# A change to a kernel

A Trainium2 kernel in raw Bass. Each change is traced through the code before it is run; then its result is given, and at the end why.

## The inputs

From the reference program:

~~~python
kernel_name = 'mk_adaln_d1_jaxref_r4_69b49a'
~~~

The reference program's inputs, by name, type and shape:

~~~text
L0_attn_out: float32 [4, 2048, 256]
L0_attn_Ww: float32 [256, 256]
L0_attn_Wr: float32 [256, 256]
L0_attn_decay: float32 [4]
L0_attn_log_alpha: float32 [4]
L0_ffn_w1_w: float32 [1024, 256]
L0_ffn_w1_s: float32 [1024]
L0_ffn_w2_w: float32 [1024, 256]
L0_ffn_w2_s: float32 [1024]
L0_ffn_h1_w: float32 [1024, 1024]
L0_ffn_h1_s: float32 [1024]
L0_ffn_h2_w: float32 [1024, 1024]
L0_ffn_h2_s: float32 [1024]
L0_ffn_w3_w: float32 [256, 1024]
L0_ffn_w3_s: float32 [256]
L0_c: float32 [4, 256]
L0_wmod: float32 [256, 1536]
~~~

## The kernel

This version passes the check below. Parts that the changes do not touch are left out, as marked.

~~~python
from contextlib import ExitStack
import numpy as np
import concourse.bass as bass
from concourse import mybir
F32 = mybir.dt.float32
F32R = mybir.dt.float32r
I32 = mybir.dt.int32
U16 = mybir.dt.uint16
ACT = mybir.ActivationFunctionType
ALU = mybir.AluOpType
AX = mybir.AxisListType
P = 128
B, T, D = 4, 2048, 256
H, DH, C = 4, 64, 64
HID = 1024
KT = D // P
HK = HID // P
NB = B // 2
NP = NB * (H // 2)
STEPS = T // C
TOK = NB * P
HB = C // 2
SB = 8
FS = SB - 1
FS_ROWS = {1: (7, 6), 2: (5, 4), 3: (3, 2, 1)}
# ... lines 26 to 31 stand in the diff
BLK_H2 = BLK_H1 + HK * HK
BLK_W3 = BLK_H2 + HK * HK
BLOCKS = BLK_W3 + HK * KT
SLOT = 8
SLOTS = BLOCKS // SLOT
UNIT_SLOTS = 2
CO_E, CO_DIST, CO_ID = 0, 1, 2
# ... lines 39 to 72 left out
def adaln_block(nc, x, wts, wv, wr, wmod, cT, scales, s3, decay, const, out):
    with ExitStack() as ctx:
        def sb(name, shape, dt=F32, c=ctx):
            return c.enter_context(nc.sbuf_tensor(name, [P] + list(shape), dt))
        def sem(name):
            return ctx.enter_context(nc.semaphore(name))
        def sems(name, n):
            return [sem(f"{name}{i}") for i in range(n)]
        main(nc, ctx, sb, sem, sems, x, wts, wv, wr, wmod, cT, scales, s3, decay, const, out)
def main(nc, ctx, sb, sem, sems, x, wts, wv, wr, wmod, cT, scales, s3, decay, const, out):
    pow_dram = nc.dram_tensor("decay_powers", (H, P), F32, kind="Internal").ap()
    duo = [ctx.enter_context(nc.psum_tensor(f"duo{i}", [P, 2, 512], F32)) for i in range(2)]
    solo = [ctx.enter_context(nc.psum_tensor(f"solo{i}", [P, 512], F32)) for i in range(2)]
    mlp = [ctx.enter_context(nc.psum_tensor(f"mlp{i}", [P, 512], F32)) for i in range(2)]
# ... lines 87 to 89 left out
    wv_sb = sb("wv_sb", [KT, D])
# ... lines 91 to 104 left out
    state = sb("state", [NP, 2, DH])
    rT = [sb(f"rT{i}", [NP, 2, C + 1]) for i in range(2)]
# ... lines 107 to 133 left out
    x_in, x_next = sem("x_in"), sem("x_next")
    decay_in, first_in, const_in, c_in, small_in = sem("decay_in"), sem("first_in"), sem("const_in"), sem("c_in"), sem("small_in")
    wmod_in, hi_in = sems("wmod_in", 2), sems("hi_in", SLOTS // UNIT_SLOTS)
    exp_ready, gamma_ready, pow_ready = sem("exp_ready"), sem("gamma_ready"), sem("pow_ready")
    pow_turned, pow_row, pow_out, pow_in, pow_full = sem("pow_turned"), sem("pow_row"), sem("pow_out"), sem("pow_in"), sem("pow_full")
    gate_done, gates_wide = sem("gate_done"), sem("gates_wide")
    rounded, checked, flag_col, flag_row, flag_set = sems("rounded", 2), sem("checked"), sem("flag_col"), sem("flag_row"), sem("flag_set")
    spread_done, mod_full, gates_spread, col_full = (sem(k) for k in (
        "spread_done", "mod_full", "gates_spread", "col_full"))
    shift_ready, gates_ready, cols_ready, near_tables, tables_ready, heads_ready, wr_ready = (sem(k) for k in (
        "shift_ready", "gates_ready", "cols_ready", "near_tables", "tables_ready", "heads_ready", "wr_ready"))
    pool_done, cleared, warm_set = sem("pool_done"), sem("cleared"), sem("warm_set")
    ident = con[:, CO_ID:CO_ID + P]
    st1 = sb("st1", [NB, 6])
    mv1 = sb("mv1", [NB, 2])
    ve1 = sb("ve1", [NB])
    rstd1 = sb("rstd1", [NB])
    h = sb("h", [NB, D])
    r = sb("r", [NB, D])
    ss = sb("ss", [NB * H])
# ... lines 154 to 166 stand in the diff
    sub_term = sb("sub_term", [2 * NP, SB])
    step_and_inv = sb("step_and_inv", [2, 2 * NP, HB])
    step_n, first_inv_t = (step_and_inv[:, i] for i in range(2))
    inv = sb("inv", [2 * NP, HB])
    diag = sb("diag", [2 * NP, C])
# ... lines 172 to 177 left out
    x1 = [sb(f"x1_{i}", [NB, D]) for i in range(2)]
# ... lines 179 to 182 left out
    xn2 = sb("xn2", [NB, D])
# ... lines 184 to 186 left out
    y = sb("y", [NB, D])
    unused = sb("unused", [1])
    w_full = sb("w_full", [SLOT, P])
    ln1_stats, ln1_mv, ln1_ve, ln1_rstd = sem("ln1_stats"), sem("ln1_mv"), sem("ln1_ve"), sem("ln1_rstd")
    h_mid, h_ready, sq_ready, ss_ready = sem("h_mid"), sem("h_ready"), sem("sq_ready"), sem("ss_ready")
    ss_floor, rinv_ready, r_ready, gah_ready, base_ready = (sem(k) for k in (
        "ss_floor", "rinv_ready", "r_ready", "gah_ready", "base_ready"))
# ... lines 194 to 199 stand in the diff
    low_ready, rows_ready, term_ready, sub_ready = sem("low_ready"), sem("rows_ready"), sem("term_ready"), sem("sub_ready")
    inv_ready, inv_t_ready, inv_moved, diag_ready = sem("inv_ready"), sem("inv_t_ready"), sem("inv_moved"), sem("diag_ready")
    step_full, step_ready, square_turned, square_ready = (sem(k) for k in (
        "step_full", "step_ready", "square_turned", "square_ready"))
    first_full, first_ready, rest_full = sem("first_full"), sem("first_ready"), sem("rest_full")
    mi_full, mi_ready, own_full, own_ready = sem("mi_full"), sem("mi_ready"), sem("own_full"), sem("own_ready")
    pred_full, inter_full, u_ready, vn_full, vn_ready, ds_full, state_ready = (sem(k) for k in (
        "pred_full", "inter_full", "u_ready", "vn_full", "vn_ready", "ds_full", "state_ready"))
    state_decayed = sem("state_decayed")
    o_state_ready, oT_ready, ao_full, ao_scaled, x1_ready = sem("o_state_ready"), sem("oT_ready"), sem("ao_full"), sem("ao_scaled"), sem("x1_ready")
    ln2_stats, ln2_mv, ln2_ve, ln2_rstd, xn2_ready = (sem(k) for k in (
        "ln2_stats", "ln2_mv", "ln2_ve", "ln2_rstd", "xn2_ready"))
    h2T_full, h2_ready, xh_ready, xl_ready = sem("h2T_full"), sem("h2_ready"), sem("xh_ready"), sem("xl_ready")
    l_full, l_act, l_ready = sems("l_full", 3), sems("l_act", 3), sems("l_ready", 3)
    prod_ready, l1_hi = sem("prod_ready"), sem("l1_hi")
    y_full, y_mid, y_ready = sems("y_full", NB), sems("y_mid", NB), sem("y_ready")
    y_out = sem("y_out")
    y_last = sems("y_last", NB)
    w_in = sem("w_in")
    y_half = sems("y_half", NB)
    layers = [(name, m, 0) for name in ("l1", "l2", "l3") for m in range(HK)]
    late = [("l3", m, 0) for m in range(HK)]
    def listed(first, columns, between):
        items = list(first)
# ... lines 224 to 246 stand in the diff
        ("intra", 0), ("fs", 0), ("fs", 1), ("fs", 2), ("fs", 3), ("expand", 0), ("far", 0), ("stats", 0, 1), ("check", 2), ("n", 1),
        ("warm", WARM_LINK), ("n", 2), ("warm", WARM_LINK), ("n", 3), ("heads", 1), ("warm", WARM_LINK), ("norm", 0, 1), ("round", 0), ("square", 0, 1), ("length", 0, 1),
        ("solve", 0), ("check", 3), ("unit", 0, 1), ("wr", 0), ("keys", 0), ("solve", 1), ("start", 0, 1), ("check", 4), ("round", 1), ("residual", 0), ("state", 0),
        ("gram", 1, 1), ("rg", 0, 1), ("intra", 0, 1), ("check", 5), ("fs", 0, 1), ("attn_out", 0), ("values", 0, 1), ("pred", 0, 1), ("warm_end", WARM_FLAG))]
    opening = [(*item, 0) for item in (
        ("norm2", 0), ("turn", 0), ("fs", 1), ("flag", 0), ("u", 0), ("flag", 1), ("ln2", 0), ("ln2", 1), ("parts", 0), ("residual", 0),
        ("round", 2), ("silu", 0))]
    second = listed([], layers[:2 * HK], {
        ("l1", 0): [("fs", 2, 0)],
        ("l1", 2): [("fs", 3, 0)],
        ("l1", 4): [("expand", 0, 0), ("far", 0, 0)],
        ("l1", 7): [("n", 1, 0), ("stats", 0, 1)],
        ("l2", 0): [("round", 3, 0), ("n", 2, 0), ("norm", 0, 1)],
# ... lines 260 to 265 left out
        ("l2", 7): [("round", 10, 0), ("values", 0, 1), ("norm2", 0, 1), ("gram", 0, 1), ("intra", 0, 1), ("residual", 0, 1)],
    })
    third = listed([], late + layers[:2 * HK], {
        ("l3", 0): [("round", 11, 0), ("fs", 0, 0)],
        ("l3", 1): [("round", 12, 0), ("pred", 0, 0), ("turn", 0, 0), ("u", 0, 0), ("fs", 1, 0)],
        ("l3", 2): [("round", 13, 0), ("fs", 2, 0)],
        ("l3", 3): [("fs", 3, 0)],
        ("l3", 4): [("ln2", 0, 0), ("expand", 0, 0), ("stats", 0, 1)],
        ("l3", 5): [("ln2", 1, 0)],
        ("l3", 6): [("n", 1, 0), ("far", 0, 0), ("norm", 0, 1), ("residual", 0, 1), ("square", 0, 1)],
        ("l3", 7): [("parts", 0, 0), ("silu", 0, 0), ("length", 0, 1), ("n", 2, 0), ("y", 0, 0), ("unit", 0, 1), ("y", 1, 0), ("n", 3, 0)],
        ("l1", 0): [("start", 0, 1)],
        ("l1", 2): [("gram", 0, 1), ("intra", 0, 1)],
# ... lines 279 to 288 stand in the diff
        return words.bitcast(U16).rearrange("p (n two) -> p two n", two=2)[:, 0, :]
    def walk(part, n, g, items):
        for name, k, ahead in items:
            a = n + ahead
            if isinstance(n, int):
                if (name, k, ahead) in late or name == "y":
                    happens = 2 <= n <= STEPS + 1
                elif name in ("l1", "l2", "norm2", "turn", "ln2", "parts", "silu"):
                    happens = 1 <= n <= STEPS
                else:
                    happens = a < STEPS
# ... lines 300 to 304 left out
    def begun(n, items):
        if items is mixed:
            return min(n + 2, STEPS) if isinstance(n, int) else n + 2
        return 3 if items is third else n + 1
# ... lines 309 to 311 left out
    def run(eng, step):
        step(1, 1, second)
        step(2, 0, third)
        passes = (STEPS - 5) // PASS
        with nc.Fori(0, passes, engines=(eng.engine,), hint_back_edge=True) as i:
            for j in range(PASS):
                step(PASS * i + 3 + j, (3 + j) % 2, mixed)
        for n in range(3 + PASS * passes, STEPS + 2):
            step(n, n % 2, mixed)
    def after(eng, semaphore, value):
        if not isinstance(value, int) or value > 0:
            eng.wait_ge(semaphore, value)
# ... lines 324 to 329 stand in the diff
        return y if second_one(a) else xin
    def h_of(a):
        return x1[1] if second_one(a) else h
    def turned_h(a):
        return mlp[0][:] if second_one(a) else duo[0][:, 0, :]
# ... lines 335 to 337 left out
        bank = mlp[e] if second_one(a) else duo[1][:, e, :]
        return bank[:, 0:NP * (C + 1)].rearrange("p (q n) -> p q n", n=C + 1)
    gated = [mlp[0], mlp[1], solo[0]]
    def nth(n, k):
        return HK * n - (HK - 1 - k)
# ... lines 343 to 350 left out
    unit = {key[:2]: u for u, key in enumerate(layers)} | {("y", b): 3 * HK + 2 * b for b in range(NB)}
    def units_done(m, u):
        return UNITS * m - (UNITS - 1 - u)
    def store_last(eng, c):
        for b in range(NB):
            eng.wait_ge(y_last[b], 1)
            eng.dma_start(tokens(out, c, STEPS - 1)[:, b:b + 1, :], y[half(c), b:b + 1, :]).then_inc(y_out, 16)
    with nc.Block() as block:
        @block.sync
        def _(sp):
# ... lines 361 to 364 left out
            def load_layers(m):
                for k in range(HK):
                    if k == 0:
                        after(sp, y_full[NB - 1], m - 1)
                    else:
                        sp.wait_ge(l_full[0], nth(m, k - 1))
                    load([(KT * i, w + KT * k, KT) for i, w in enumerate((BLK_W1, BLK_W2))])
                for k in range(HK):
                    if k == 0:
                        sp.wait_ge(l_full[0], nth(m, HK - 1))
                    else:
                        sp.wait_ge(l_full[1], nth(m, k - 1))
                    load([(0, BLK_H1 + HK * k, HK)])
            def load_late(m):
                for k in range(HK):
                    if k == 0:
                        sp.wait_ge(l_full[1], nth(m, HK - 1))
                    else:
                        sp.wait_ge(l_full[2], nth(m, k - 1))
                    load([(0, BLK_H2 + HK * k, HK)])
            def load_last(m):
                for k in range(NB):
                    if k == 0:
                        sp.wait_ge(l_full[2], nth(m, HK - 1))
# ... lines 389 to 393 left out
            def program(general):
                run(sp, lambda *args: step(general, *args))
# ... lines 396 to 401 left out
                sp.wait_ge(keys_in, 64 * (n + 1))
                for c in range(2):
                    sp.dma_start(last[C * c:C * c + 1], r[C * c + C - 1:C * c + C]).then_inc(last_in, 16)
            def move_inverse(a):
# ... lines 406 to 411 stand in the diff
            def attention(a, p):
                sp.wait_ge(base_ready, a + 1)
                if not isinstance(a, int) or a + 1 < STEPS:
                    load_tokens(a + 1)
                sp.wait_ge(r_ready, a + 1)
                keys(p)
# ... lines 418 to 429 stand in the diff
                        move_inverse(n + 1)
                    if not whole and n == STEPS + 1:
                        store_last(sp, 0)
                    else:
                        sp.wait_ge(y_ready, n - 1)
                        for c in range(2):
                            sp.dma_start(tokens(out, c, n - 2), y[half(c)]).then_inc(y_out, 16)
                if general and (whole or n <= STEPS):
# ... lines 438 to 443 stand in the diff
            sp.dma_start(con[:, CO_FIRST:CO_N], const[:, CO_FIRST:CO_N]).then_inc(const_in, 16)
            sp.wait_ge(wmod_in[1], 16)
            for i in range(SLOTS // UNIT_SLOTS):
                if i >= 2:
# ... lines 448 to 455 left out
                if i == 4:
                    sp.wait_ge(cleared, 1)
                    sp.wait_ge(r_ready, 1)
# ... lines 459 to 463 left out
            sp.wait_ge(r_ready, 2)
# ... lines 465 to 472 left out
            sp.wait_ge(y_out, 32 * (STEPS + 1))
        @block.gpsimd
        def _(pool):
            def rsqrt(dst, src, done):
                pool.tensor_tensor(dst[:], src[:], minus_half[:, 0:src.shape[1]], ALU.pow).then_inc(done, 1)
            def stats(a):
                pool.wait_ge(ln1_ve, a + 1)
                rsqrt(rstd1, ve1, ln1_rstd)
            def length(a):
# ... lines 482 to 487 left out
            def step(n, g, items):
                def part(name, k, a, p):
                    now = a + 1
                    if name == "round":
                        for u in ROUNDS_POOL.get(k, ()):
                            slot = slice(SLOT * u, SLOT * (u + 1))
                            pool.wait_ge(checked, u // UNIT_SLOTS + 1)
                            pool.tensor_copy(w_hi[:, slot, :], w_raw[:, slot, :]).then_inc(rounded[1], 1)
# ... lines 496 to 501 left out
                    if name == "residual":
                        if items is alone:
                            pool.wait_ge(gates_ready, NB)
                        if items is alone:
                            pool.wait_ge(r_ready, 2)
                        if items is opening:
                            pool.wait_ge(xl_ready, n)
                        pool.wait_ge(h_ready, now)
# ... lines 510 to 513 left out
                    if name == "rg":
                        if items is alone:
                            pool.wait_ge(heads_ready, 1)
                        pool.wait_ge(rT_ready, now)
                        pool.tensor_tensor(rg[:].rearrange("p (b q) c n -> p b (q c) n", b=NB),
                                           rT[p][:].rearrange("p (b q) c n -> p b (q c) n", b=NB)[:, :, :, 1:C + 1],
                                           head_decay[:].rearrange("p q c n -> p (q c) n").unsqueeze(1).to_broadcast([P, NB, H, C]),
                                           ALU.mult).then_inc(rg_ready, 1)
# ... lines 522 to 529 left out
                    if name == "l1":
                        pool.wait_ge(l1_hi, nth(n, k))
# ... lines 532 to 570 left out
        def _(act):
            def block_diagonal(a):
# ... lines 573 to 577 left out
                ins.then_inc(diag_ready, 1)
            def new_values(a):
                act.wait_ge(vn_full, a + 1)
                act.copy(vn[:].rearrange("p q e n -> p (q e n)"), solo[1][:]).then_inc(vn_ready, 1)
            def step(n, g, items):
                def part(name, k, a, p):
# ... lines 584 to 590 left out
                    if name == "round":
                        for u in ROUNDS_ACT.get(k, ()):
                            slot = slice(SLOT * u, SLOT * (u + 1))
                            act.wait_ge(checked, u // UNIT_SLOTS + 1)
                            act.copy(w_hi[:, slot, :], w_raw[:, slot, :]).then_inc(rounded[0], 1)
                    if name == "spread":
                        act.wait_ge(gate_done, 5)
                        act.copy(gate_cols[:].rearrange("p g k b n -> p (g k b) n"),
                                 gate_col[:].rearrange("p g k b -> p (g k b)").unsqueeze(2).to_broadcast([P, 2 * KT * B, C])).then_inc(gates_wide, 1)
                    if name == "gates":
                        for b in range(NB):
                            act.wait_ge(gates_spread, b + 1)
                            act.copy(mods[:, b, 2:4, :], mlp[b][:].rearrange("p (k d) -> p k d", k=2)).then_inc(gates_ready, 1)
                        act.wait_ge(cols_ready, 1)
# ... lines 605 to 611 stand in the diff
                    if name == "gram":
                        act.wait_ge(gram_full, now)
                        after(act, far_ready, a)
                        for e in range(2):
                            act.copy(gram[:, e], grams(a, e)[:, :, 0:C]).then_inc(gram_ready[e], 1)
                    if name == "n" and k == 3:
                        block_diagonal(a)
                    if name == "lead" or name == "solve" and k == 0:
                        act.wait_ge(own_full, now)
                        act.copy(vn[:].rearrange("p q e n -> p (q e n)"), solo[1][:]).then_inc(own_ready, 1)
                        act.wait_ge(mi_full, now)
                        act.activation(mi[:].rearrange("p k n -> p (k n)"), duo[0][:, 1, 2 * NP * HB:4 * NP * HB], ACT.Copy, scale=-1.0).then_inc(mi_ready, 1)
                    if name == "old":
                        act.wait_ge(inter_full, a)
                        act.copy(o_state[:].rearrange("p (b q) n -> p b (q n)", b=NB), duo[1][:, :, NP * DH:2 * NP * DH]).then_inc(o_state_ready, 1)
# ... lines 627 to 639 left out
                    if name == "l1":
                        act.wait_ge(l_full[0], nth(n, k))
                        if k >= 2:
                            act.wait_ge(prod_ready, nth(n, k - 2))
                        act.activation(gate[k % 2][:], gated[k % 3][:, 0:TOK], ACT.Silu,
                                       scale=scale_sb[:, 0, k:k + 1]).then_inc(l_act[0], 1)
                        for j in ([k - 1] if k > 0 else []) + ([k] if k == HK - 1 else []):
                            act.wait_ge(prod_ready, nth(n, j))
                            act.copy(act_hi[0][:, j, :], full[j % 3][:]).then_inc(l1_hi, 1)
                    if name in ("l2", "l3"):
                        layer, m = (1 if name == "l2" else 2), of_step(name, k, n)
                        act.wait_ge(l_full[layer], nth(m, k))
                        if k >= 2:
                            act.wait_ge(l_ready[layer], nth(m, k - 2))
                        else:
                            act.wait_ge(l_ready[layer - 1], nth(m, HK - 2 + k))
                        s = scale_sb[:, layer + 1, k:k + 1]
                        act.activation(full[k % 2][:], mlp[k % 2][:, 0:TOK], ACT.Gelu, scale=s)
                        act.activation(act_hi[layer % 2][:, k, :], mlp[k % 2][:, 0:TOK], ACT.Gelu, scale=s).then_inc(l_act[layer], 1)
                walk(part, n, g, items)
            act.dma_start(cT_sb[:], cT).then_inc(c_in, 16)
            act.dma_start(wmod_sb[:, :, 0:2 * D], wmod[:, :, 0:2 * D]).then_inc(wmod_in[0], 16)
# ... lines 662 to 665 left out
            act.dma_start(wmod_sb[:, :, 2 * D:6 * D], wmod[:, :, 2 * D:6 * D]).then_inc(wmod_in[1], 16)
# ... lines 667 to 672 left out
            act.activation(ca1[:, 1, :], duo[1][:, 1, D:2 * D], ACT.Identity, bias=1.0).then_inc(shift_ready, 1)
# ... lines 674 to 681 left out
        def _(dve):
# ... lines 683 to 693 left out
            def norm(name, nxt):
                a = nxt - 1
                if name == "stats":
                    if second_one(a):
                        dve.wait_ge(x_next, 32)
                    else:
                        dve.wait_ge(x_in, 32 * nxt - 32 if not isinstance(a, int) or a > 1 else 32)
                    norm_stats(x_of(a), st1, mv1, ve1, nxt, ln1_stats, ln1_mv, ln1_ve)
                if name == "norm":
# ... lines 703 to 705 left out
                    h_a, x_a = h_of(a), x_of(a)
# ... lines 707 to 712 left out
                    ins.then_inc(h_ready, 1)
                if name == "square":
                    dve.wait_ge(h_ready, nxt)
# ... lines 716 to 721 left out
                if name == "unit":
                    dve.wait_ge(rinv_ready, nxt)
                    dve.tensor_tensor(r[:].rearrange("p b (h d) -> p (b h) d", h=H), h_of(a)[:].rearrange("p b (h d) -> p (b h) d", h=H),
                                      rinv[:].unsqueeze(2).to_broadcast([P, NB * H, DH]), ALU.mult).then_inc(r_ready, 1)
# ... lines 726 to 737 left out
            def step(n, g, items):
                def low_part(layer, k):
                    dve.tensor_tensor(act_lo[layer % 2][:, k, :], full[k % 2][:], act_hi[layer % 2][:, k, :].bitcast(F32),
                                      ALU.subtract).then_inc(l_ready[layer], 1)
                def part(name, k, a, p):
# ... lines 743 to 754 left out
                            a = NPAIR + H + hp
                            ins = dve.tensor_scalar(wr_turned[:, hp, :], wr_turned[:, hp, :], gam[:, a:a + 1], None, ALU.mult)
                        ins.then_inc(wr_ready, 1)
                    if name == "start":
                        dve.wait_ge(rT_full, now)
# ... lines 760 to 765 stand in the diff
                        dve.tensor_tensor(by_head, by_head,
                                          tail_decay[:].unsqueeze(1).unsqueeze(3).to_broadcast([P, NB, H, DH]), ALU.mult).then_inc(kg_ready, 1)
                    if name == "intra":
                        if items is alone:
                            dve.wait_ge(tables_ready, 1)
                        dve.wait_ge(gram_ready[1], now)
                        for e in range(2):
                            ins = dve.tensor_tensor(intra[p][:, e], grams(a, e)[:, :, 1:C + 1], intra_mask[:, e].rearrange("p b q n -> p (b q) n"), ALU.mult)
                        ins.then_inc(intra_ready, 1)
                    if name == "u":
                        dve.wait_ge(v_ready, now)
                        dve.wait_ge(pred_full, a)
                        by_head = v[p][:].rearrange("p b (q e d) -> p e (b q) d", e=2, d=DH)
                        dve.tensor_tensor(by_head, by_head, duo[0][:, :, 0:NP * DH].rearrange("p e (q d) -> p e q d", q=NP), ALU.subtract).then_inc(u_ready, 1)
                    if name == "fs" and k == 0:
                        dve.wait_ge(near_ready, now)
                        dve.tensor_reduce(low[:], near[:].rearrange("p e q (a n) -> p (e q) n a", n=SB), AX.X, ALU.add).then_inc(low_ready, 1)
                        dve.tensor_copy(sub[:], con[:, CO_EYE:CO_EYE + SB].unsqueeze(1).to_broadcast([P, 2 * NP, SB])).then_inc(sub_ready, 1)
                    if name == "fs" and k > 0:
                        rows, at = {}, 0
# ... lines 786 to 816 left out
                    if name == "state":
# ... lines 818 to 822 left out
                        if items is alone:
                            dve.tensor_copy(o, outputs).then_inc(oT_ready, 1)
                            dve.tensor_copy(s, change).then_inc(state_ready, 1)
                        else:
# ... lines 827 to 829 left out
                            dve.tensor_tensor(s, s, change, ALU.add).then_inc(state_ready, 1)
                    if name == "attn_out":
# ... lines 832 to 834 left out
                        dve.tensor_tensor(xo[:], duo[1][:, 0, :].rearrange("p (b n) -> p b n", b=NB),
                                          ga, ALU.mult).then_inc(ao_scaled, 1)
                        dve.wait_ge(ao_scaled, now)
# ... lines 838 to 852 left out
                    if name == "l1":
                        dve.wait_ge(l_act[0], nth(n, k))
                        if k >= 3:
                            dve.wait_ge(l_ready[0], nth(n, k - 3))
                        up, s = gated[k % 3][:, TOK:2 * TOK], scale_sb[:, 1, k:k + 1]
                        dve.scalar_tensor_tensor(full[k % 3][:], up, s, gate[k % 2][:], ALU.mult, ALU.mult).then_inc(prod_ready, 1)
                    if name in ("l2", "l3"):
                        layer, m = (1 if name == "l2" else 2), of_step(name, k, n)
                        dve.wait_ge(l_act[layer], nth(m, k))
                        low_part(layer, k)
                    if name == "y":
# ... lines 864 to 867 left out
                        dve.tensor_tensor(y[:, k, :], mlp[k][:, 0:D], gbs[:, k, :], ALU.mult).then_inc(y_mid[k], 1)
# ... lines 869 to 930 left out
            dve.tensor_copy(pow_row_sb[0:H, :], solo[1][0:H, 0:P]).then_inc(pow_row, 1)
# ... lines 932 to 934 left out
            dve.tensor_scalar(ca1[:, 0, :], duo[1][:, 0, D:2 * D], 1.0, None, ALU.add).then_inc(shift_ready, 1)
# ... lines 936 to 945 left out
        def _(pe):
# ... lines 947 to 961 left out
            def old_state(b, hp, c, e):
                q, col = b * (H // 2) + hp, NP * DH + (2 * hp + c) * C
                return pe.matmul(duo[1][half(1 - e), b, col:col + C], state[half(e), q, c, :], rg[half(e), q, c, :], start=True, stop=True)
            def corner(m, e, q, c):
                return pe.matmul(solo[1][quarter(c, 1), q * P + DH * e:q * P + DH * e + DH], mi[quarter(c, 0), m, :],
# ... lines 967 to 970 left out
            def step(general, n, g, items):
                def weights_in(m, u):
                    pe.wait_ge(w_in, 32 * units_done(m, u))
                def product(dst, w, parts, is_first, is_last):
                    for i, part in enumerate(parts):
# ... lines 976 to 982 stand in the diff
                        if k == 2:
                            pe.wait_ge(v_ready, begun(n, items))
                        if k == 0:
                            if items is second:
                                pe.wait_ge(rounded[1], 4)
# ... lines 988 to 992 left out
                        if k >= 3:
                            pe.wait_ge(prod_ready, nth(n, k - 3))
                        if general:
                            weights_in(n, unit[name, k])
                        for i, w in enumerate((BLK_W1, BLK_W2)):
                            for j in range(KT):
                                mm = product(bank[:, i * TOK:(i + 1) * TOK], (w_hi[:, w + KT * k + j, :], w_full[:, KT * i + j, :]),
                                             (xh[:, j, :], xl[:, j, :]), j == 0, j == KT - 1)
                        mm.then_inc(l_full[0], 1)
                    if name in ("l2", "l3"):
# ... lines 1003 to 1028 stand in the diff
                    rows = slice(k * P, (k + 1) * P)
                    if k == 0 and js[0] == 0:
                        pe.wait_ge(l_act[2], nth(m, HK - 2))
                        if items is third:
                            pe.wait_ge(rounded[1], 9)
                    if k == 1 and js[0] == 0:
                        pe.wait_ge(l_act[2], nth(m, HK - 1))
                    for j in js:
                        if first_time:
                            pe.wait_ge(l_ready[2], nth(m, j))
                        u, first = unit["y", k] + j // (HK // 2), KT * (j % (HK // 2))
                        if general and first == 0:
                            weights_in(m, u)
                        w3 = w_hi[:, BLK_W3 + KT * j:BLK_W3 + KT * (j + 1), :].rearrange("p a n -> p (a n)")
                        w3_full = w_full[:, first:first + KT, :].rearrange("p a n -> p (a n)")
                        for i, part in enumerate((hi, lo)):
                            ops = (part[:, j, rows].bitcast(F32), w3_full) if general else (part[:, j, rows], w3)
                            mm = pe.matmul(mlp[k][:, 0:D], *ops, start=j == 0 and i == 0, stop=j == HK - 1 and i == 1)
                        if general and j == HK // 2 - 1:
                            mm.then_inc(y_half[k], 1)
                    if js[-1] == HK - 1:
# ... lines 1050 to 1057 stand in the diff
                        last_layer(0, True, range(HK - 1))
                    if name == "y" and k == 1 and not general:
                        last_layer(1, False, range(HK // 2))
                        last_layer(0, True, range(HK - 1, HK))
                        last_layer(1, False, range(HK // 2, HK))
                    if name == "gates":
                        pe.wait_ge(cols_ready, 1)
                        pe.wait_ge(gates_wide, 1)
                        for b in range(NB):
                            for i in range(2 * KT):
                                mm = pe.transpose(mlp[b][:, i * P:(i + 1) * P], gate_cols[:, i // KT, i % KT, 2 * b:2 * b + 2, :].rearrange("p b n -> p (b n)"), ident)
                            mm.then_inc(gates_spread, 1)
# ... lines 1070 to 1073 left out
                    if name == "flag" and k == 0:
                        pe.wait_ge(flag_col, 1)
                        pe.transpose(duo[1][0:1, 1, 0:P], any_low[:], ident).then_inc(flag_row, 1)
                    if name == "ready":
                        pe.wait_ge(small_in, 5 * 16)
                    if name == "tables":
# ... lines 1080 to 1082 left out
                        pe.matmul(solo[0][:, 0:H * C], con[:, CO_TURN:CO_TURN + P], flat, start=True, stop=True).then_inc(pow_full, 1)
                    if name == "heads" and k == 0:
                        flat = hank[:].rearrange("p h n -> p (h n)")
                        pe.matmul(solo[1][:, 0:H * C], con[:, CO_ROW:CO_ROW + P], flat, start=True, stop=True).then_inc(pow_full, 1)
                    if name == "start":
                        pe.wait_ge(h_ready, now)
                        if second_one(a):
                            pe.wait_ge(gates_ready, NB)
                        else:
                            after(pe, state_ready, a if items is second else a - 1)
# ... lines 1093 to 1099 stand in the diff
                            mm = pe.transpose(in_r[:, q * P:(q + 1) * P], r[:, b, hp * P:(hp + 1) * P], ident)
                        mm.then_inc(rT_full, 1)
# ... lines 1102 to 1116 stand in the diff
                        pe.wait_ge(rT_ready, now)
                        if second_one(a):
                            pe.wait_ge(hT_ready, now)
                        if items is second:
                            pe.wait_ge(ao_scaled, a)
                        for q, c, e in blocks:
                            mm = pe.matmul(grams(a, e)[half(c), q, :], rT[p][half(e), q, c, 0:C], rT[p][half(e), q, c, :], start=True, stop=True)
# ... lines 1124 to 1130 stand in the diff
                        for q, c, e in blocks:
                            mm = pe.matmul(duo[0][half(c), e, q * DH:(q + 1) * DH], rT[p][half(e), q, c, 0:C],
                                           state[half(e), q, c, :], start=True, stop=True)
                        mm.then_inc(pred_full, 1)
                    if name == "n":
                        pe.wait_ge(const_in, 16)
                        if k == 1:
                            pe.wait_ge(cross_ready, now)
                            pe.wait_ge(inv_ready, now)
                            if items is third:
                                pe.wait_ge(state_ready, a)
                        if k == 2:
                            pe.wait_ge(step_ready, now)
                            pe.wait_ge(inv_t_ready, now)
                            if items is third:
                                pe.wait_ge(ao_scaled, a)
# ... lines 1147 to 1149 left out
                        for m in range(2 * NP) if k == 1 else ():
                            for c in range(2):
                                mm = first_term(m, c, c)
                        for e, q, c, i in quarters if k > 1 else ():
                            rows, m = quarter(c, i), e * NP + q
                            if k == 2:
                                mm = square_and_term(m, rows)
                            if k == 3:
                                back = quarter(1 - c if items is mixed else c, i)
                                mm = pe.matmul(of_head(duo[1][back, 1, 0:2 * NP * HB])[:, m, :], square_t[rows, m, :], first_two[rows, m, :], start=True, stop=True)
                        mm.then_inc({1: step_full, 2: first_full, 3: rest_full}[k], 1)
# ... lines 1161 to 1180 left out
                    if name == "lead" or name == "solve" and k == 0:
# ... lines 1182 to 1187 left out
                        pe.wait_ge(diag_ready, now)
# ... lines 1189 to 1191 left out
                        else:
                            pe.wait_ge(rg_ready, a)
# ... lines 1194 to 1211 left out
                    if name == "solve" and k == 1:
# ... lines 1213 to 1215 left out
                        for e, q, c, i in quarters:
                            if i == 0:
                                mm = corner(e * NP + q, e, q, c)
                        mm.then_inc(vn_full, 1)
                    if name == "state":
# ... lines 1221 to 1225 left out
                        for q, c, e in blocks:
                            mm = pe.matmul(duo[0][half(e), c, NP * C + q * DH:NP * C + (q + 1) * DH], kg[p][half(c), q, e, :],
                                           vn[half(c), q, e, :], start=True, stop=True)
                        mm.then_inc(ds_full, 1)
                    if name == "attn_out":
# ... lines 1231 to 1233 left out
                        for b in range(NB):
                            for hp in range(H // 2):
                                mm = pe.matmul(duo[1][:, 0, b * D:(b + 1) * D], o_state[:, b * (H // 2) + hp, :], wr_turned[:, hp, :],
                                               start=hp == 0, stop=hp == H // 2 - 1)
                        mm.then_inc(ao_full, 1)
                    if name == "turn":
# ... lines 1240 to 1242 left out
                        for kt in range(KT):
                            for b in range(NB):
                                mm = pe.transpose(solo[1][:, (kt * NB + b) * P:(kt * NB + b + 1) * P], xn2[:, b, kt * P:(kt + 1) * P], ident)
                        mm.then_inc(h2T_full, 1)
                walk(part, n, g, items)
            def shift(b):
                for k in range(KT):
                    mm = pe.matmul(duo[1][:, b, :], scB[:, k, 2 * b:2 * b + 2, :].rearrange("p b n -> p (b n)"), wmod_sb[:, k, 0:2 * D],
# ... lines 1251 to 1262 left out
            for q, col in enumerate([c * D + k * P for c in (3, 4, 2, 5) for k in range(KT)]):
                for k in range(KT):
                    mm = pe.matmul(mlp[0][:, B * q:B * q + B], wmod_sb[:, k, col:col + P], scT[:, k, :], start=k == 0, stop=k == KT - 1)
# ... lines 1266 to 1306 left out
~~~

## The check

Each version is built for the chip and then run in the instruction-level simulator with its race detector on. The run must end, and the outputs must be finite and agree with the reference within bounds. A version can fail by a data race, a semaphore race, a deadlock, NaN or inf, wrong values, a read of memory that it has not written, or a refusal by the build. The simulator fills memory that was never written with NaN and refuses most reads of bytes that still belong to an earlier tile.

## Change 1, to the kernel above

~~~diff
--- before.py
+++ after.py
@@ -26,6 +26,10 @@
 FS_PARTS = len(FS_ROWS)
 MASKS = 3
 PASS = 12
+BETWEEN = 3
+SQ = 32
+SQS = P // SQ
+MOVES = 16 * SQS * SQS
 EPS = 1e-5
 BLK_W1, BLK_W2 = 0, HK * KT
 BLK_H1 = BLK_W2 + HK * KT
@@ -154,13 +158,14 @@
     ssm = sb("ssm", [NB * H])
     rinv = sb("rinv", [NB * H])
     base = [sb(f"base{i}", [NB, D]) for i in range(2)]
-    hT = sb("hT", [KT, NB, P])
+    hT = sb("hT", [NB, KT, P])
     v = [sb(f"v{i}", [NB, D]) for i in range(2)]
     kg = [sb(f"kg{i}", [NP, 2, DH]) for i in range(2)]
     gram = sb("gram", [2, NP, C])
     intra = [sb(f"intra{i}", [2, NP, C]) for i in range(2)]
     rg = sb("rg", [NP, 2, C])
     near, cross, far = (sb(k, [2, NP, C]) for k in ("near", "cross", "far"))
+    h_blocks, r_blocks = (t[:].rearrange("p e q n -> p (e q n)") for t in (near, cross))
     low = sb("low", [2 * NP, SB])
     sub = sb("sub", [2 * NP, SB])
     sub_rows = sb("sub_rows", [2 * NP * 2 * SB])
@@ -194,6 +199,7 @@
     hT_full, hT_ready, rT_full, rT_ready = (sem(k) for k in ("hT_full", "hT_ready", "rT_full", "rT_ready"))
     v_full, v_ready, kg_ready = sem("v_full"), sem("v_ready"), sem("kg_ready")
     keys_in, last_in = sem("keys_in"), sem("last_in")
+    h_turned, r_turned, hT_in, rT_in = sem("h_turned"), sem("r_turned"), sem("hT_in"), sem("rT_in")
     gram_full, intra_ready, rg_ready = sem("gram_full"), sem("intra_ready"), sem("rg_ready")
     gram_ready, silu_loaded = sems("gram_ready", 2), sem("silu_loaded")
     near_ready, cross_ready, far_ready = sem("near_ready"), sem("cross_ready"), sem("far_ready")
@@ -224,23 +230,21 @@
         for item in columns:
             items += [item] + between.get(item[:2], [])
         return items
-    mixed = listed([("rg", 0, 0), ("start", 0, 1)], late + layers[:2 * HK], {
-        ("l3", 0): [("norm2", 0, 0)],
-        ("l3", 1): [("values", 0, 1), ("pred", 0, 0), ("gram", 0, 1), ("turn", 0, 0), ("intra", 0, 1), ("u", 0, 0)],
-        ("l3", 2): [("fs", 0, 1)],
-        ("l3", 3): [("fs", 1, 1)],
-        ("l3", 4): [("fs", 2, 1)],
-        ("l3", 5): [("ln2", 0, 0), ("fs", 3, 1)],
-        ("l3", 6): [("ln2", 1, 0), ("expand", 0, 1)],
+    mixed = listed([("rg", 0, 0), ("norm2", 0, 0)], late + layers[:2 * HK], {
+        ("l3", 1): [("values", 0, 1), ("pred", 0, 0), ("gram", 0, 1), ("turn", 0, 0), ("intra", 0, 1), ("u", 0, 0), ("fs", 0, 1)],
+        ("l3", 2): [("fs", 1, 1), ("residual", 0, 1)],
+        ("l3", 3): [("fs", 2, 1)],
+        ("l3", 4): [("fs", 3, 1)],
+        ("l3", 5): [("ln2", 0, 0), ("expand", 0, 1)],
+        ("l3", 6): [("ln2", 1, 0)],
         ("l3", 7): [("parts", 0, 0), ("silu", 0, 0), ("y", 0, 0), ("y", 1, 0)],
-        ("l1", 7): [("lead", 0, 0), ("far", 0, 1), ("stats", 0, 2)],
-        ("l2", 0): [("old", 0, 0), ("norm", 0, 2)],
+        ("l1", 7): [("stats", 0, 2), ("lead", 0, 0), ("far", 0, 1)],
+        ("l2", 0): [("old", 0, 0), ("norm", 0, 2), ("flip", 0, 2)],
         ("l2", 1): [("keys", 0, 0)],
         ("l2", 2): [("join", 0, 0), ("square", 0, 2)],
         ("l2", 3): [("length", 0, 2)],
-        ("l2", 4): [("n", 3, 1), ("state", 0, 0)],
-        ("l2", 5): [("unit", 0, 2)],
-        ("l2", 6): [("attn_out", 0, 0), ("residual", 0, 2)],
+        ("l2", 4): [("n", 3, 1), ("unit", 0, 2), ("state", 0, 0), ("flip", 1, 2)],
+        ("l2", 6): [("attn_out", 0, 0)],
     })
     alone = [(*item, 0) if len(item) == 2 else item for item in (
         ("check", 0), ("ready", 0), ("start", 0), ("spread", 0), ("tables", 0), ("gram", 0), ("heads", 0), ("check", 1), ("values", 0), ("gates", 0), ("warm", WARM_CHAIN),
@@ -279,10 +283,10 @@
         ("l1", 7): [("solve", 0, 0), ("fs", 0, 1), ("fs", 1, 1)],
         ("l2", 0): [("old", 0, 0), ("values", 0, 1), ("keys", 0, 0), ("fs", 2, 1)],
         ("l2", 1): [("solve", 1, 0), ("fs", 3, 1), ("expand", 0, 1), ("stats", 0, 2)],
-        ("l2", 2): [("state", 0, 0), ("norm", 0, 2)],
+        ("l2", 2): [("state", 0, 0), ("norm", 0, 2), ("flip", 0, 2)],
         ("l2", 3): [("far", 0, 1), ("n", 1, 1), ("square", 0, 2)],
-        ("l2", 4): [("length", 0, 2), ("attn_out", 0, 0), ("residual", 0, 2)],
-        ("l2", 5): [("n", 2, 1), ("unit", 0, 2)],
+        ("l2", 4): [("length", 0, 2), ("attn_out", 0, 0)],
+        ("l2", 5): [("n", 2, 1), ("unit", 0, 2), ("flip", 1, 2)],
         ("l2", 7): [("n", 3, 1)],
     })
     def low_halves(words):
@@ -324,6 +328,8 @@
     def tokens(dram, c, t):
         rows = slice(t * C, (t + 1) * C) if isinstance(t, int) else bass.ds(t * C, C)
         return dram[c::2, rows, :].rearrange("b p d -> p b d")
+    def moved(a):
+        return not isinstance(a, int) or a > 3
     def second_one(a):
         return isinstance(a, int) and a == 1
     def x_of(a):
@@ -406,6 +412,22 @@
                 sp.wait_ge(inv_t_ready, a + 1)
                 for c in range(2):
                     sp.dma_start(first_inv_t[half(1 - c)], square_t[half(c)]).then_inc(inv_moved, 16)
+            def move_blocks(a, p):
+                sp.wait_ge(v_full, a)
+                sp.wait_ge(h_turned, a - 3)
+                blocks_of = h_blocks.rearrange("p (q c n) -> p q c n", q=NP, n=SQ)
+                for i in range(SQS):
+                    for c in range(SQS):
+                        to = hT[SQ * c:SQ * c + SQ].rearrange("p b k n -> p (b k) n")
+                        sp.dma_start(to[:, :, SQ * i:SQ * i + SQ], blocks_of[SQ * i:SQ * i + SQ, :, c, :]).then_inc(hT_in, 16)
+                sp.wait_ge(pred_full, a - 2)
+                sp.wait_ge(rg_ready, a - 2)
+                sp.wait_ge(r_turned, a - 3)
+                blocks_of = r_blocks.rearrange("p (q c n) -> p q c n", q=NP, n=SQ)
+                for i in range(SQS):
+                    at = 1 + SQ * (i % 2)
+                    for c in range(SQS):
+                        sp.dma_start(rT[p][SQ * c:SQ * c + SQ, :, i // 2, at:at + SQ], blocks_of[SQ * i:SQ * i + SQ, :, c, :]).then_inc(rT_in, 16)
             def load_tokens(t):
                 for c in range(2):
                     sp.dma_start(xin[half(c)], tokens(x, c, t)).then_inc(x_in, 16)
@@ -418,12 +440,12 @@
                 last_token(a)
             def step(general, n, g, items):
                 whole = not isinstance(n, int)
-                if items is mixed and (whole or n + 1 < STEPS):
-                    attention(n + 1, 1 - g)
                 if whole or 2 <= n <= STEPS + 1:
                     if general:
                         load_late(n - 1)
                         load_last(n - 1)
+                    if items is mixed and (whole or n + 1 < STEPS):
+                        attention(n + 1, 1 - g)
                     if items is third:
                         attention(n + 1, 1 - g)
                     if items is mixed and (whole or n + 1 < STEPS):
@@ -438,6 +460,8 @@
                     load_layers(n)
                 if items is second:
                     attention(n + 1, 1 - g)
+                if items in (third, mixed) and (whole or n + 2 < STEPS):
+                    move_blocks(n + 2, g)
             sp.dma_start(dec[:], decay).then_inc(decay_in, 16)
             sp.dma_start(con[:, 0:CO_FIRST], const[:, 0:CO_FIRST]).then_inc(first_in, 16)
             load_tokens(0)
@@ -605,7 +629,7 @@
                         act.wait_ge(small_in, 5 * 16)
                     if name == "start":
                         act.wait_ge(hT_full, now)
-                        act.copy(hT[:].rearrange("p k b n -> p (k b n)"), turned_h(a)).then_inc(hT_ready, 1)
+                        act.copy(hT[:].rearrange("p b k n -> p (b k n)"), turned_h(a)).then_inc(hT_ready, 1)
                     if name == "values":
                         act.wait_ge(v_full, now)
                         act.copy(v[p][:].rearrange("p b n -> p (b n)"), solo[0][:]).then_inc(v_ready, 1)
@@ -760,6 +784,14 @@
                         rT_cols, before = (rT[i][:].rearrange("p q c n -> p (q c) n") for i in (p, 1 - p))
                         dve.tensor_copy(rT_cols[:, :, 0:1], before[:, :, C:C + 1])
                         dve.tensor_copy(rT_cols[:, :, 1:C + 1], turned_r(a).rearrange("p (q n) -> p q n", n=C)).then_inc(rT_ready, 1)
+                    if name == "flip" and k == 0:
+                        dve.wait_ge(h_ready, now)
+                        dve.transpose(h_blocks, h[:].rearrange("p b d -> p (b d)")).then_inc(h_turned, 1)
+                    if name == "flip" and k == 1:
+                        dve.wait_ge(r_ready, now)
+                        dve.transpose(r_blocks, r[:].rearrange("p b d -> p (b d)")).then_inc(r_turned, 1)
+                        rT_cols, before = (rT[i][:].rearrange("p q c n -> p (q c) n") for i in (p, 1 - p))
+                        dve.tensor_copy(rT_cols[:, :, 0:1], before[:, :, C:C + 1]).then_inc(rT_ready, 1)
                     if name == "keys":
                         dve.wait_ge(keys_in, 64 * now)
                         by_head = kg[p][:].rearrange("p (b q) e d -> p b (q e) d", b=NB)
@@ -976,7 +1008,7 @@
                         general_ops = (w[1], part.bitcast(F32)) if general else (w[0], part)
                         mm = pe.matmul(dst, *general_ops, start=is_first and i == 0, stop=is_last and i == 1)
                     return mm
-                def layer(name, k):
+                def layer(name, k, js=range(HK)):
                     bank = gated[k % 3] if name == "l1" else mlp[k % 2]
                     m = of_step(name, k, n)
                     if name == "l1":
@@ -1003,26 +1035,28 @@
                         i = 1 if name == "l2" else 2
                         hi, lo = act_hi[(i - 1) % 2], act_lo[(i - 1) % 2]
                         w = (BLK_H1 if i == 1 else BLK_H2) + HK * k
-                        if k < 2:
-                            pe.wait_ge(prod_ready if i == 1 else l_act[i - 1], nth(m, HK - 2 + k))
-                        if k >= 2:
-                            pe.wait_ge(l_act[i], nth(m, k - 2))
-                        if general:
-                            weights_in(m, unit[name, k])
-                        if items is mixed and name == "l2" and k == 2 and (not isinstance(n, int) or n + 1 < STEPS):
-                            pe.wait_ge(inv_moved, 32 * n - 64)
-                        if items is second:
-                            pe.wait_ge(rounded[0], k + 1)
-                        if i == 2 and isinstance(n, int) and n == 2:
-                            if k < 5:
-                                pe.wait_ge(rounded[0], 9 + k)
-                            else:
-                                pe.wait_ge(rounded[1], k)
-                        for j in range(HK):
+                        if js[0] == 0:
+                            if k < 2:
+                                pe.wait_ge(prod_ready if i == 1 else l_act[i - 1], nth(m, HK - 2 + k))
+                            if k >= 2:
+                                pe.wait_ge(l_act[i], nth(m, k - 2))
+                            if general:
+                                weights_in(m, unit[name, k])
+                            if items is mixed and name == "l2" and k == 2 and (not isinstance(n, int) or n + 1 < STEPS):
+                                pe.wait_ge(inv_moved, 32 * n - 64)
+                            if items is second:
+                                pe.wait_ge(rounded[0], k + 1)
+                            if i == 2 and isinstance(n, int) and n == 2:
+                                if k < 5:
+                                    pe.wait_ge(rounded[0], 9 + k)
+                                else:
+                                    pe.wait_ge(rounded[1], k)
+                        for j in js:
                             if k == 0:
                                 pe.wait_ge(l_ready[i - 1], nth(m, j))
                             mm = product(bank[:, 0:TOK], (w_hi[:, w + j, :], w_full[:, j, :]), (hi[:, j, :], lo[:, j, :]), j == 0, j == HK - 1)
-                        mm.then_inc(l_full[i], 1)
+                        if js[-1] == HK - 1:
+                            mm.then_inc(l_full[i], 1)
                 def last_layer(k, first_time, js):
                     m = n - 1
                     hi, lo = act_hi[0], act_lo[0]
@@ -1050,8 +1084,15 @@
                         mm.then_inc(y_full[k], 1)
                 def part(name, k, a, p):
                     now = a + 1
-                    if name in ("l1", "l2", "l3"):
+                    paired = name == "l3" and k < 2 and items is mixed and not general
+                    if name in ("l1", "l2", "l3") and not paired:
                         layer(name, k)
+                    if paired and k == 0:
+                        layer("l3", 0, range(HK - 1))
+                    if paired and k == 1:
+                        layer("l3", 1, range(BETWEEN))
+                        layer("l3", 0, range(HK - 1, HK))
+                        layer("l3", 1, range(BETWEEN, HK))
                     if name == "y" and general:
                         last_layer(k, k == 0, range(HK))
                     if name == "y" and k == 0 and not general:
@@ -1093,7 +1134,7 @@
                         h_a, in_h, in_r = h_of(a), turned_h(a), turned_r(a)
                         for kt in range(KT):
                             for b in range(NB):
-                                mm = pe.transpose(in_h[:, (kt * NB + b) * P:(kt * NB + b + 1) * P], h_a[:, b, kt * P:(kt + 1) * P], ident)
+                                mm = pe.transpose(in_h[:, (b * KT + kt) * P:(b * KT + kt + 1) * P], h_a[:, b, kt * P:(kt + 1) * P], ident)
                         mm.then_inc(hT_full, 1)
                         pe.wait_ge(r_ready, now)
                         for q, (b, hp) in enumerate(pair_of):
@@ -1102,15 +1143,20 @@
                     if name == "values":
                         if items is alone:
                             pe.wait_ge(tables_ready, 1)
-                        pe.wait_ge(hT_ready, now)
+                        if items is not mixed:
+                            pe.wait_ge(hT_ready, now)
                         if items in (second, third):
                             pe.wait_ge(prod_ready, nth(n, HK - 3))
                         if items is mixed:
+                            pe.wait_ge(hT_in, MOVES * n - 2 * MOVES)
+                            pe.wait_ge(rT_in, MOVES * n - 2 * MOVES)
                             pe.wait_ge(rT_ready, n + 1)
                             pe.wait_ge(prod_ready, nth(n - 1, HK - 3))
+                            pe.wait_ge(ao_scaled, n)
+                            pe.wait_ge(state_ready, n)
                         for b in range(NB):
                             for kt in range(KT):
-                                mm = pe.matmul(solo[0][:, b * D:(b + 1) * D], hT[:, kt, b, :], wv_sb[:, kt, :], start=kt == 0, stop=kt == KT - 1)
+                                mm = pe.matmul(solo[0][:, b * D:(b + 1) * D], hT[:, b, kt, :], wv_sb[:, kt, :], start=kt == 0, stop=kt == KT - 1)
                         mm.then_inc(v_full, 1)
                     if name == "gram":
                         pe.wait_ge(const_in, 16)
@@ -1124,7 +1170,11 @@
                         mm.then_inc(gram_full, 1)
                     if name == "pred":
                         pe.wait_ge(const_in, 16)
-                        pe.wait_ge(hT_ready, now if items is alone else begun(n, items))
+                        if items is mixed and isinstance(n, int):
+                            pe.wait_ge(ao_scaled, n)
+                            pe.wait_ge(state_ready, n)
+                        if items is not mixed:
+                            pe.wait_ge(hT_ready, now if items is alone else begun(n, items))
                         pe.wait_ge(rT_ready, now if items is alone else begun(n, items))
                         if items is alone:
                             pe.wait_ge(state_ready, a)
~~~

### Trace

1. The hunks, in order.
- Constants: BETWEEN=3, SQ=32, SQS=4, MOVES=16·16=256.
- `hT` becomes [NB, KT, P]. `h_blocks` and `r_blocks` alias `near` and `cross` (512 columns each).
- New semaphores h_turned, r_turned, hT_in, rT_in.
- `mixed`: drops `start`, adds flip 0/1 with ahead 2, moves norm2, fs, expand and unit earlier, and moves residual to l3 2 with ahead 1. `third`: adds flips and drops residual ahead 2.
- SP: new `move_blocks`; `attention` now follows load_late/load_last.
- ACT: `hT` copy in the new order. DVE: flip transposes and the column-0 copy of `rT`.
- PE: `layer` takes js; l3 0 and 1 are interleaved; transposes into b-k order; new waits in values and pred.

2. Layout of `hT`. The old and new orders hold the same bytes. `start` now writes column block (b*KT+kt), ACT copies "p (b k n)", and values reads `hT[:, b, kt, :]`. All three agree for a=0..3.

3. Index map of the DMA path. A 32x32 block transpose puts input (32i+s, 32j+r) at (32i+r, 32j+s). `h` has tokens on partitions and 512 features (b, kt, c, r), so j=4q+c with q=b·2+kt. Partition 32i+r, block (q,c), column s is therefore feature 32c+r, token 32i+s. The DMA sends `blocks_of[SQ*i.., :, c, :]` to partitions 32c.., columns 32i... This is right for i=0,c=0 and for i=3,c=3 (tokens 96..127, features 96..127). For `rT`, i=3 gives chunk 1, at=33, columns 33..64: right for width C+1=65. DMA partitions come from dim 0 on both sides. DVE's 32x32 block transpose from SBUF to SBUF is what the Trainium skill describes; operands start at partition 0.

4. Counts. Third (n=2) flips a=4, so h_turned=1=a-3, and `move_blocks(4, 0)` uses p=0=4%2. At n=3 values(4) waits hT_in 256·3-512=256, exactly one move. At n=15, values(16) waits 3328=13·256, the moves for 4..16. At n=29 flip(31) runs and move(31) passes `n+2 < STEPS`; values(31) at n=30 waits 7168=28·256, the moves 4..31. Could a later move's increments satisfy an earlier wait? Move a+1 waits `v_full` >= a+1, meaning values(a), which follows both waits on PE. No partial counts mix, which is the DMA hazard the Trainium skill warns of.

5. `rT_ready`: start gives 1..4 for a=0..3, flip(4) gives 5. Gram(4) waits now=5; pred(3) waits begun=5. At n=31 begun is min(33,32)=32, which flip(31) delivers. `hT_ready` stops at 4; values and pred skip it in mixed, and gram uses it only for a==1.

6. Is `hT` overwritten while read? Move(a) waits `v_full` >= a, so values(a-1) has completed. For `rT[p]`, the readers of a-2 are gram, pred and rg. Pred_full a-2 covers pred and, by PE's order of completion, the earlier gram; rg_ready a-2 covers Pool. Flip(a-1)'s copy also reads column C of that buffer; pred(a-2) waited rT_ready >= a, which is that copy. For a=4 the copy is start(3)'s, and DVE passed intra(3), behind gram(3)'s wait for rT_ready 4, before r_turned. Closed.

7. Does flip(a) read column C of rT[1-p] before the DMA lands? At n=3, a=5 reads rT[0] written by move(4). DVE passed intra(4), behind gram_ready, behind PE's rT_in wait. Ordered. The column-0 write follows u(n), which waited pred(n), the last reader of that column.

8. Does Pool's rg(n) see the DMA columns? `rT_ready` alone proves only column 0. In step n-1 PE waited rT_in before values(n); later l1 units lead through l_full, l_act, prod_ready and l1_hi to `pool.wait_ge(l1_hi, nth(n, k))`. Pool has thus passed behind the DMA before rg(n) in step n. Closed by that chain.

9. Aliases. Flip 0 writes `near` at l2 0, after fs(n+1) and expand(n+1) at l3 1..5. Flip 1 writes `cross` at l2 4, after n 3 and state on DVE; the third step of the inverse comes after cross has been multiplied. The mixed-phase lines for the first two terms are left out. In the next step the writers of near and cross follow gram(n+2), which follows both hT_in and rT_in waits, so the DMA reads are finished.

10. Removed `start` waits. It carried state_ready and guarded duo[0]/duo[1]. Values now waits ao_scaled n and state_ready n; at n=31, where values(32) does not run, pred's integer branch adds them. ACT's block_diagonal of step n-1 is older than ACT l2 7, whose l_act[1] count l3 1 waits for, before gram writes duo[1].

11. Residual. Third no longer does a=4; mixed n=3 does it with ahead 1, so base_ready stays consecutive. `h` is rewritten by norm(n+2) at l2 0: stats needs x_in, whose load follows base_ready n+2, so residual(n+1) is done reading h and xin. At n=3, stats(5) waits 32·6-32=160, the loads 0,2,3,4,5. The left-out lines of norm and square are not shown.

12. Deadlock on SP. In general mode attention(n+1) follows load_last, which depends on l3/y progress; those depend on move(n+1), issued in step n-1. Residual(n+1) needs an earlier h. Move(n+2) waits for values(n+1), pred(n), rg(n) and the flips of step n, none of which needs that move. DVE stats at l1 7 comes after attention can issue. No cycle on printed lines.

13. Split layers. l3 0 runs j=0..6 in mlp[0]; l3 1 runs j=0..2 in mlp[1] after l_act[1] of unit 7; then j=7 with its l_ready wait and l_full increment; then l3 1 j=3..7. Different banks, start and stop each once per bank, l_full[2] in order 0, 1. General mode bypasses the split.

14. Weighing. The riskiest access is rg reading DMA-written `rT` without a direct rT_in wait; `pool.wait_ge(l1_hi, nth(n, k))` closes it transitively. Residual doubt lies in left-out readers of near and cross and hidden waits. The forecast is that the version passes.

Verdict before the run: it passes the check (chance of passing: 76 in 100).

### Result

The version failed with a data race.

~~~text
PsumBankConflict: PSUM bank conflict (core 0): PE WRITE(duo1) and the earlier Activation READ(duo1) both use PSUM bank 3, partitions 64-95, and nothing orders them: the earlier instruction is Activation instruction #175 and engine PE is only synchronized with Activation instructions through #173.
Prior Instruction I-5230 : ACT Activation out=[dt.float32@diag_set+32:[[512, 128], [64, 8], [1, 32]]] in=[dt.float32@duo1_set+512:[[1024, 128], [1, 256]], 0, dt.float32@con_set+335:[[688, 128], [1, 1]], 0] func=ActivationFunctionType.Copy  update:S[diag_ready]++1
Current Instruction I-29212 :  PE Matmult out=[dt.float32@duo1_set+66048:[[1024, 64], [1, 65]]] in=[dt.float32@rT0_set+33345:[[520, 64], [1, 65]], dt.float32@rT0_set+33345:[[520, 64], [1, 64]]] start_tensor_calc=True stop_tensor_calc=True tile_size=(64, 64) tile_position=(64, 64) 
~~~

## Trying a fix

The message pairs ACT's `diag_ready` activation, #175, reading `duo[1][:, 1, 0:256]`, with a PE gram matmul into partitions 64 and up of that bank. PE knows ACT only through #173. `rT0` fits gram(4), the first mixed gram, at n=3. Step 10 assumed `block_diagonal` precedes ACT's l2 7; mixed has `("n", 3, 1)` at l2 4, but `third` has it at l2 7, behind that unit. So `l_act[1]`, awaited by l3 1, likely ends at #173. Formerly `values` waited `hT_ready` for ACT's `start` copy of a=4, later in ACT's order; `if items is not mixed:` removed that cover. PE must wait for block_diagonal(a-1), count a. The wait belongs in gram: values writes solo[0] and pred duo[0], so neither needs it.

~~~diff
--- before.py
+++ after.py
@@ -1164,4 +1164,6 @@
                         if second_one(a):
                             pe.wait_ge(hT_ready, now)
+                        if items is mixed:
+                            pe.wait_ge(diag_ready, a)
                         if items is second:
                             pe.wait_ge(ao_scaled, a)
~~~

Each a adds one to `diag_ready`, as lead's wait for `now` shows, so count 4 at gram(4) covers block_diagonal(3), and later steps keep the same relation. That ACT work belongs to step n-1 and needs the earlier `rest_full`, so no cycle arises. Increments come from one engine in order. The remaining risk is another order that the removed `start` supplied, or an alias of near or cross in left-out lines, hidden behind this first fault. Chance of passing: 75 in 100.

The patched version passed the check.

The pass confirms that one PE wait before gram orders the reported pair; no other access was refused, though the patched version was not run on a chip. It is a cure: gram can no longer overtake `block_diagonal`. From n=4 on, the order already followed from l3 1's wait. Overlap between gram(4) and that ACT work is given up. The mixed branch of `values` would also serve. That `l_act[1]` ends at #173 leans on left-out lines, and so does the try's statement of what `block_diagonal` needs: the start of its body is not printed.

## Why change 1 failed

The rule comes from the Trainium skill's PSUM page: two engines on one bank and quadrant must be ordered, reads and writes alike, even at different addresses. In the original kernel, `("start", 0, 1)` in `mixed` supplied the order: ACT's `hT` copy came after all its work of the step before, and PE passed `pe.wait_ge(hT_ready, now)` ahead of gram. On a chip nothing orders the failing pair either; the skill says a collision raises an error and returns wrong data. Whether PE's intervening matmuls would hide it in time is not run.

The trace in hindsight. Step 10 failed: "ACT's block_diagonal of step n-1 is older than ACT l2 7, whose l_act[1] count l3 1 waits for". That holds where step n-1 is `mixed`, but was assumed for n=3 too, whose predecessor is `third`; `listed` puts an entry's items after its layer item.

Step 5 noted that values and pred skip `hT_ready` in mixed, but treated that only as a matter of `hT` data. It did not ask which older ACT instructions that wait also covered. Step 10 named the right pair and the tensor `duo[1]`, but its other waits, `ao_scaled` and `state_ready`, are DVE's and reach only attn_out(2) and state(2), both earlier in n=2. The recounted values in steps 4 and 11 stand.

To carry over. When a change removes a stage and its semaphore wait, list every earlier instruction on the signalling engine that the wait also ordered, and test the replacement order at every step, above all where the previous step used a different schedule list, as at the first mixed step here.
